# A change to a kernel

A Trainium2 kernel in Tile for eight cores. Each change is traced through the code before it is run; then its result is given, and at the end why.

## The inputs

From the reference program:

~~~python
kernel_name = 'mk_seq_preln_d1_jaxref_r4_dba53b'
~~~

The reference program's inputs, by name, type and shape, before any split over the cores:

~~~text
L0_attn_hidden_states: bfloat16 [8, 1024, 256]
L0_attn_cos: bfloat16 [256, 16]
L0_attn_sin: bfloat16 [256, 16]
L0_attn_wq: bfloat16 [256, 256]
L0_attn_bq: bfloat16 [256]
L0_attn_wk: bfloat16 [256, 256]
L0_attn_wv: bfloat16 [256, 256]
L0_attn_bv: bfloat16 [256]
L0_attn_wo: bfloat16 [256, 256]
L0_attn_bo: bfloat16 [256]
L0_ffn_gate_w: bfloat16 [16, 256]
L0_ffn_Wg: bfloat16 [16, 512, 256]
L0_ffn_Wu: bfloat16 [16, 512, 256]
L0_ffn_Wd: bfloat16 [16, 256, 512]
L0_ffn_Ws_g: bfloat16 [512, 256]
L0_ffn_Ws_u: bfloat16 [512, 256]
L0_ffn_Ws_d: bfloat16 [256, 512]
~~~

## The kernel

This version passes the check below. Lines that stand in the diff are not repeated here, as marked.

~~~python
from concourse import mybir
import concourse.bass as bass
from concourse.kernels.custom_comms.mesh import tile_mesh_allgather_device
BF = mybir.dt.bfloat16
F32 = mybir.dt.float32
I32 = mybir.dt.int32
AF = mybir.ActivationFunctionType
OP = mybir.AluOpType
AX = mybir.AxisListType
PSUM = bass.MemoryType.PSUM
ALL = [list(range(8))]
EPS = 1e-5
# ... lines 13 to 18 stand in the diff
def kernel(tc, ins, outs):
    nc = tc.nc
    x_in = ins["L0_attn_hidden_states"]
    wtp_ = tc.tile_pool(name="wtp", bufs=1)
    wtp = wtp_.__enter__()
    const = tc.tile_pool(name="const", bufs=1)
    cp = const.__enter__()
    atc_ = tc.tile_pool(name="atc", bufs=1)
    ac = atc_.__enter__()
# ... lines 28 to 80 stand in the diff
    x1 = cp.tile([128, NT, 256], F32, name="x1")
    h2 = cp.tile([128, NT, 256], BF, name="h2")
# ... lines 83 to 88 stand in the diff
            for k in range(2):
                nc.sync.dma_start(dst[:, k, e0:e0 + n, :].rearrange("p e f -> p (e f)"), src[:, k * 128:(k + 1) * 128], transpose=True)
        for k in range(4):
            nc.sync.dma_start(wTd[:, k, e0:e0 + n, :].rearrange("p e f -> p (e f)"), wd[:, k * 128:(k + 1) * 128], transpose=True)
    def layernorm(pool, src, t0, n, tag):
        st_ = pool.tile([128, n, 6], F32, name=f"st_{tag}", tag=f"st{n}")
        mv = pool.tile([128, n, 2], F32, name=f"mv_{tag}", tag=f"mv{n}")
        for i in range(n):
            nc.vector.bn_stats(st_[:, i, :], src[:, t0 + i, :])
            nc.vector.bn_aggr(mv[:, i, :], st_[:, i, :])
        rs = pool.tile([128, n], F32, name=f"rs_{tag}", tag=f"rs{n}")
        nc.scalar.activation(rs[:], mv[:, :, 1], AF.Ln, bias=epsb[:])
        nc.scalar.activation(rs[:], rs[:], AF.Exp, scale=-0.5)
        return mv, rs
    tri = cp.tile([128, 128], BF, name="tri")
    onesb = cp.tile([128, 128], BF, name="onesb")
    iot = cp.tile([128, 128], BF, name="iot")
    grp = cp.tile([128, 8, 16], BF, name="grp")
    jp1 = cp.tile([128, 1], F32, name="jp1")
    def routing_consts():
        nc.gpsimd.memset(tri[:], 1.0)
        nc.gpsimd.affine_select(out=tri[:], in_=tri[:], compare_op=OP.is_ge, fill=0.0, base=0,
                                pattern=[[1, 128]], channel_multiplier=-1)
        nc.gpsimd.memset(onesb[:], 1.0)
        iot_i = ac.tile([128, 128], I32, name="iot_i")
        nc.gpsimd.iota(iot_i[:], pattern=[[1, 128]], base=1, channel_multiplier=0)
        nc.gpsimd.tensor_copy(iot[:], iot_i[:])
        grp1 = ac.tile([128, 16], F32, name="grp1")
        nc.vector.tensor_reduce(grp1[:], idf[:].rearrange("p (j e) -> p e j", e=16), AX.X, OP.add)
        nc.gpsimd.tensor_copy(grp[:], grp1[:].unsqueeze(1).broadcast_to([128, 8, 16]))
        jw_i = ac.tile([128, 8, 16], I32, name="jw_i")
        nc.gpsimd.iota(jw_i[:], pattern=[[1, 8], [0, 16]], base=1, channel_multiplier=0)
        jw = ac.tile([128, 128], F32, name="jw")
        nc.gpsimd.tensor_copy(jw[:], jw_i[:].rearrange("p j e -> p (j e)"))
        nc.gpsimd.tensor_tensor(jw[:], jw[:], idf[:], op=OP.mult)
        nc.vector.tensor_reduce(jp1[:], jw[:], AX.X, OP.add)
    with tc.tile_pool(name="att", bufs=1) as ap_, tc.tile_pool(name="pp", bufs=4) as ppool, \
            tc.tile_pool(name="wk", bufs=2) as wk, tc.tile_pool(name="wk1", bufs=1) as wk1, \
            tc.tile_pool(name="sc", bufs=2, space=PSUM) as scp, \
            tc.tile_pool(name="avp", bufs=1, space=PSUM) as avp, \
            tc.tile_pool(name="misc", bufs=1, space=PSUM) as mp:
        def misc(dt=F32):
            return mp.tile([128, 512 if dt == F32 else 1024], dt, name="m_f" if dt == F32 else "m_b", tag="m")
        xn = ap_.tile([128, NT, 256], BF, name="xn")
        xT = ap_.tile([128, 2, 1024], BF, name="xT")
        qT = [ap_.tile([128, 1024], BF, name=f"qT{g}") for g in range(4)]
# ... lines 135 to 149 stand in the diff
                nc.vector.tensor_copy(xT[:, 1, hf * 512:(hf + 1) * 512], tp[:, 512:1024])
            else:
                nc.vector.tensor_copy(xT[:, :, hf * 512:(hf + 1) * 512], tp[:].rearrange("p (k n) -> p k n", k=2))
        def proj_mm(ps, nm, g, hf):
# ... lines 154 to 274 stand in the diff
                while n and queue:
                    (g, kt, h), p, i = queue.pop(0)
                    n -= 1
                    if kt == 0 and h == 0:
                        cur[g] = avp.tile([128, 512], F32, name="av", tag="av")
                    o = cur[g]
# ... lines 281 to 291 stand in the diff
                v = tr[:, 0:512].rearrange("p (q h d) -> p q h d", q=4, h=4)
                rc = wk.tile([128, 4, 4, 1], F32, name="rc", tag="rc")
                nc.vector.reciprocal(rc[:], v[:, :, :, 16:17])
                nc.vector.tensor_tensor(att[:, qh * 4:qh * 4 + 4, g * 64:(g + 1) * 64].rearrange("p q (h d) -> p q h d", d=16),
                                        v[:, :, :, 0:16], rc[:].broadcast_to([128, 4, 4, 16]), op=OP.mult)
            n3 = (len(tiles) + 2) // 3
            for T in range(n3):
                part = tiles[3 * T:3 * T + 3]
                s = scp.tile([128, 3, 512], F32, name="s", tag="s")
                for i, (g, kt, h) in enumerate(part):
                    nc.tensor.matmul(s[:, i, :], lhsT=kT[g][h * 32:h * 32 + 32, kt * 128:(kt + 1) * 128],
                                     rhs=qT[g][h * 32:h * 32 + 32, qh * 512:(qh + 1) * 512], start=True, stop=True)
                p = ppool.tile([128, 3, 512], BF, name="p", tag="p")
# ... lines 305 to 327 stand in the diff
            tc.tile_pool(name="psB", bufs=1, space=PSUM) as pb:
        whl = mo.tile([128, NT, 16, 2], BF, name="whl")
        nc.gpsimd.tensor_copy(whl[:, :, :, 0], st[:])
        nc.gpsimd.tensor_tensor(whl[:, :, :, 1], st[:], whl[:, :, :, 0], op=OP.subtract)
        srp_ = tc.tile_pool(name="srp", bufs=1)
        srp = srp_.__enter__()
        st8 = srp.tile([128, NT, 8, 16], F32, name="st8")
        nc.vector.tensor_copy(st8[:], st[:].unsqueeze(2).broadcast_to([128, NT, 8, 16]))
        se = srp.tile([128, 1024], F32, name="se")
        for hf in range(2):
            sep = pa.tile([128, 512], F32, name="sep", tag="x")
            for i in range(4):
                nc.tensor.transpose(sep[:, i * 128:(i + 1) * 128], st8[:, hf * 4 + i].rearrange("p j e -> p (j e)"), idf[:])
            nc.scalar.copy(se[:, hf * 512:(hf + 1) * 512], sep[:])
        rm = mo.tile([128, 1], F32, name="rm")
        nc.vector.tensor_reduce(rm[:], se[:], AX.X, OP.max)
        stepw = mo.tile([128, SEARCH], F32, name="stepw")
        for i in range(SEARCH):
            nc.vector.tensor_scalar(stepw[:, i:i + 1], rm[:], 1.001 * 9.0 ** -(i + 1), None, op0=OP.mult)
        lo = mo.tile([128, 1], F32, name="lo0")
        nc.vector.memset(lo[:], 0.0)
        junk = srp.tile([128, 1024], BF, name="junk")
        x2 = x1
        def ffn_gu(e, rhs_of_k, n):
            hT = mw.tile([128, 4, 128], BF, name="hT", tag="hT")
            gp = pa.tile([128, 4, 128], F32, name="gp", tag="gp")
            up = pa.tile([128, 4, 128], F32, name="up", tag="up")
            for ft in range(4):
                for dst, j in ((gp, 0), (up, 1)):
                    for k in range(2):
                        nc.tensor.matmul(dst[:, ft, :], lhsT=(wTg, wTu)[j][:, k, e, ft * 128:ft * 128 + 128],
                                         rhs=rhs_of_k(k), start=(k == 0), stop=(k == 1))
            gg = mw.tile([128, 4, 128], BF, name="gg", tag="gg")
            nc.scalar.activation(gg[:], gp[:], AF.Gelu)
            nc.vector.tensor_tensor(hT[:], gg[:], up[:], op=OP.mult)
            return hT
        def ffn_down(e, hT, ps):
# ... lines 365 to 371 stand in the diff
        for i in range(SEARCH):
            thr = mw.tile([128, 1], F32, name="thr", tag="thr")
            nc.vector.scalar_tensor_tensor(thr[:], jp1[:], stepw[:, i:i + 1], lo[:], op0=OP.mult, op1=OP.add)
            cnt = mw.tile([128, 1], F32, name="cnt", tag="cnt")
            nc.vector.tensor_scalar(junk[:], se[:], thr[:], None, op0=OP.is_ge, op1=OP.add, accum_out=cnt[:])
            ind = mw.tile([128, 1], BF, name="ind", tag="ind")
            nc.vector.tensor_scalar(ind[:], cnt[:], CAP - 0.5, None, op0=OP.is_ge)
            nn = pb.tile([128, 1], F32, name="nn", tag="sp")
            nc.tensor.matmul(nn[:], lhsT=grp[:].rearrange("p j e -> p (j e)"), rhs=ind[:], start=True, stop=True)
            lo2 = mw.tile([128, 1], F32, name="lo2", tag="lo2")
            nc.vector.scalar_tensor_tensor(lo2[:], nn[:], stepw[:, i:i + 1], lo[:], op0=OP.mult, op1=OP.add)
            lo = lo2
            if i < 8:
                shared(i)
        tb = mo.tile([16, 128], F32, name="tb")
        nc.vector.tensor_copy(tb[:], lo[0:16, :].broadcast_to([16, 128]))
        tps = pb.tile([128, 16], F32, name="tps", tag="sp")
        nc.tensor.transpose(tps[:], tb[:], idf[0:16, 0:16])
        mask = mo.tile([128, NT, 16], BF, name="mask")
        nc.vector.tensor_tensor(mask[:], st[:], tps[:].unsqueeze(1).broadcast_to([128, NT, 16]), op=OP.is_ge)
        csm = pa.tile([128, NT, 16], F32, name="csm", tag="x")
        nc.tensor.matmul(csm[:].rearrange("p t e -> p (t e)"), lhsT=tri[:], rhs=mask[:].rearrange("p t e -> p (t e)"),
                         start=True, stop=False, skip_group_check=True)
        for t in range(NT - 1):
            nc.tensor.matmul(csm[:, t + 1:, :], lhsT=onesb[:], rhs=mask[:, t:t + 1, :].broadcast_to([128, NT - 1 - t, 16]),
                             start=False, stop=(t == NT - 2), skip_group_check=True)
        slot = mo.tile([128, NT, 16], F32, name="slot")
        nc.vector.tensor_tensor(slot[:], csm[:], mask[:], op=OP.mult)
        srp_.__exit__(None, None, None)
        exq_ = tc.tile_pool(name="exq", bufs=1)
        exq = exq_.__enter__()
        selT = exq.tile([128, NE, 1024], BF, name="selT")
        eo = exq.tile([128, NE, 256], BF, name="eo")
        for e in range(NE):
            sel = mw.tile([128, NT, 128], BF, name="sel", tag="sel")
            for t in range(NT):
                eng = nc.gpsimd if t in (3, 7) else nc.vector
                eng.tensor_scalar(sel[:, t, :], iot[:], slot[:, t, e:e + 1], None, op0=OP.is_equal)
            xp = pa.tile([128, 512], F32, name="xp", tag="x")
            for k in range(2):
                for t in range(NT):
                    nc.tensor.matmul(xp[:, k * 128:(k + 1) * 128], lhsT=h2[:, t, k * 128:(k + 1) * 128], rhs=sel[:, t, :],
                                     start=(t == 0), stop=(t == NT - 1))
            for t in range(NT):
                nc.tensor.matmul(xp[:, 256:258], lhsT=sel[:, t, :], rhs=whl[:, t, e, :], start=(t == 0), stop=(t == NT - 1))
            xk = mw.tile([128, 2, 128], BF, name="xk", tag="xk")
            nc.scalar.copy(xk[:].rearrange("p k n -> p (k n)"), xp[:, 0:256])
            wc = mw.tile([128, 1], F32, name="wc", tag="wc")
            nc.vector.tensor_reduce(wc[:], xp[:, 256:258], AX.X, OP.add)
            sp = pb.tile([128, 1024], BF, name="sp", tag="sp")
            for t in range(NT):
                nc.tensor.transpose(sp[:, t * 128:(t + 1) * 128], sel[:, t, :], idb[:])
            nc.vector.tensor_copy(selT[:, e, :], sp[:])
            hT = ffn_gu(e + 1, lambda k: xk[:, k, :], 128)
            ps = pb.tile([128, 256], F32, name="dp", tag="dp")
            ffn_down(e + 1, hT, ps[:])
            nc.scalar.activation(eo[:, e, :], ps[:], AF.Copy, scale=wc[:])
        y = mo.tile([128, NT, 256], BF, name="y")
        for t in range(NT):
            ps = pa.tile([128, 256], F32, name="yp", tag="x")
            for e in range(NE):
                nc.tensor.matmul(ps[:], lhsT=selT[:, e, t * 128:(t + 1) * 128], rhs=eo[:, e, :], start=(e == 0), stop=(e == NE - 1))
            nc.vector.tensor_tensor(y[:, t, :], ps[:], x2[:, t, :], op=OP.add)
        every = wtp.tile([128, 8, 2048], BF, name="every", offset=0)
        tile_mesh_allgather_device(tc, every[:], y[:].rearrange("p t d -> p (t d)"), "R p f -> S p R f", replica_groups=ALL)
        for r in range(8):
            nc.sync.dma_start(outs[0][r].rearrange("(t p) d -> p t d", p=128), every[:, r, :].rearrange("p (t d) -> p t d", t=NT))
        exq_.__exit__(None, None, None)
    const.__exit__(None, None, None)
    wtp_.__exit__(None, None, None)
~~~

## The check

Each version is built for the chip and then run in the instruction-level simulator with its race detector on. The run must end, and the outputs must be finite and agree with the reference within bounds. A version can fail by a data race, a semaphore race, a deadlock, NaN or inf, wrong values, a read of memory that it has not written, or a refusal by the build. The simulator fills memory that was never written with NaN and refuses most reads of bytes that still belong to an earlier tile. Tile gives a tile its slot at its first write; tiles of one tag take their slots in the order in which the code first writes them, while other ready work may be reordered; a deadlock over slots is found when the kernel is built.

## Change 1, to the kernel above

~~~diff
--- before.py
+++ after.py
@@ -13,6 +13,7 @@
 NT = 8
 NE = 16
 CAP = 128
+SAFE = 60.0
 SEARCH = 9
 def input_shard_spec():
     return {"L0_attn_hidden_states": (("core_a", "core_b", "hbm"), None, None)}
@@ -28,53 +29,66 @@
     nc.scalar.preload_act_table_set("natural_log_exp_and_others")
     x_sb = ac.tile([128, NT, 256], BF, name="x_sb")
     xr = x_in[0].rearrange("(t p) d -> p t d", p=128)
-    for i in range(4):
-        nc.sync.dma_start(x_sb[:, 2 * i:2 * i + 2, :], xr[:, 2 * i:2 * i + 2, :])
-    wraw = {}
-    for nm in ("wk", "wq", "wv", "wo"):
-        t = ac.tile([128, 2, 256], BF, name=f"{nm}_sb")
-        nc.scalar.dma_start(t[:], ins["L0_attn_" + nm][:, :].rearrange("(k p) n -> p k n", p=128))
-        wraw[nm] = t
-    brow = ac.tile([1, 2, 256], BF, name="brow")
-    nc.scalar.dma_start(brow[:, 0, :], ins["L0_attn_bq"][:].unsqueeze(0))
+    wraw = {nm: ac.tile([128, 2, 256], BF, name=f"{nm}_sb") for nm in ("wk", "wq", "wv", "wo")}
+    def load_w(eng, nm):
+        eng.dma_start(wraw[nm][:], ins["L0_attn_" + nm][:, :].rearrange("(k p) n -> p k n", p=128))
+    brow = ac.tile([1, 256], BF, name="brow")
     cs_sb = ac.tile([128, 2, 2, 16], BF, name="cs_sb")
+    bv_bc = ac.tile([128, 256], BF, name="bv_bc")
+    bo_row = ac.tile([1, 256], BF, name="bo_row")
+    gw_sb = ac.tile([16, 256], BF, name="gw_sb")
+    nc.sync.dma_start(x_sb[:, 0:2, :], xr[:, 0:2, :])
+    nc.scalar.dma_start(x_sb[:, 2:4, :], xr[:, 2:4, :])
+    load_w(nc.sync, "wk")
+    load_w(nc.scalar, "wq")
+    nc.gpsimd.dma_start(brow[:], ins["L0_attn_bq"][:].unsqueeze(0))
+    nc.sync.dma_start(x_sb[:, 4:8, :], xr[:, 4:8, :])
+    load_w(nc.sync, "wv")
+    nc.sync.dma_start(bv_bc[:], ins["L0_attn_bv"][:].partition_broadcast(128))
     nc.sync.dma_start(cs_sb[:, 0], ins["L0_attn_cos"][:, :].rearrange("(t p) d -> p t d", p=128))
     nc.sync.dma_start(cs_sb[:, 1], ins["L0_attn_sin"][:, :].rearrange("(t p) d -> p t d", p=128))
-    bv_bc = ac.tile([128, 256], BF, name="bv_bc")
-    nc.sync.dma_start(bv_bc[:], ins["L0_attn_bv"][:].partition_broadcast(128))
-    bo_bc = ac.tile([128, 256], BF, name="bo_bc")
-    nc.sync.dma_start(bo_bc[:], ins["L0_attn_bo"][:].partition_broadcast(128))
-    gw_sb = ac.tile([16, 256], BF, name="gw_sb")
+    load_w(nc.sync, "wo")
+    nc.sync.dma_start(bo_row[:], ins["L0_attn_bo"][:].unsqueeze(0))
     nc.sync.dma_start(gw_sb[:], ins["L0_ffn_gate_w"][:, :])
-    wpad = {}
-    for nm in ("wk", "wq"):
-        wpad[nm] = ac.tile([128, 2, 16, 32], BF, name=f"{nm}_pad")
-        nc.vector.memset(wpad[nm][:], 0.0)
     idf = cp.tile([128, 128], F32, name="idf")
     nc.gpsimd.memset(idf[:], 0.0)
     nc.gpsimd.affine_select(out=idf[:], in_=idf[:], compare_op=OP.not_equal, fill=1.0, base=0,
                             pattern=[[-1, 128]], channel_multiplier=1)
     idb = cp.tile([128, 128], BF, name="idb")
     nc.gpsimd.tensor_copy(idb[:], idf[:])
-    bpad = ac.tile([1, 2, 16, 32], BF, name="bpad")
-    nc.vector.memset(bpad[:], 0.0)
-    nc.vector.memset(bpad[:, 1, :, 16:17], 1.0)
+    epsb = cp.tile([128, 1], F32, name="epsb")
+    nc.vector.memset(epsb[:], EPS)
     one1 = ac.tile([1, 1], BF, name="one1")
     nc.vector.memset(one1[:], 1.0)
-    epsb = cp.tile([128, 1], F32, name="epsb")
-    nc.vector.memset(epsb[:], EPS)
+    wpad = {}
+    for nm in ("wk", "wq"):
+        wpad[nm] = ac.tile([128, 2, 16, 32], BF, name=f"{nm}_pad")
+        nc.vector.memset(wpad[nm][:], 0.0)
+    bpad = ac.tile([1, 20, 32], BF, name="bpad")
+    nc.gpsimd.memset(bpad[:], 0.0)
+    nc.gpsimd.memset(bpad[:, 16:20, 16:17], 1.0)
     vA = ac.tile([128, NT, 16, 32], BF, name="vA")
-    nc.vector.memset(vA[:, :, :, 16:32], 0.0)
-    nc.vector.memset(vA[:, :, :, 16:17], 1.0)
+    nc.gpsimd.memset(vA[:, :, :, 16:32], 0.0)
+    nc.gpsimd.memset(vA[:, :, :, 16:17], 1.0)
     csp = ac.tile([128, 2, 2, 4, 32], BF, name="csp")
-    nc.vector.memset(csp[:, 0], 1.0)
-    nc.vector.memset(csp[:, 1], 0.0)
     rot = ac.tile([128, 4, 32], BF, name="rot")
-    nc.gpsimd.memset(rot[:], 0.0)
-    nc.gpsimd.affine_select(out=rot[:, :, 0:8], in_=rot[:, :, 0:8], compare_op=OP.not_equal, fill=-1.0,
-                            base=-8, pattern=[[-32, 4], [-1, 8]], channel_multiplier=1)
-    nc.gpsimd.affine_select(out=rot[:, :, 8:16], in_=rot[:, :, 8:16], compare_op=OP.not_equal, fill=1.0,
-                            base=0, pattern=[[-32, 4], [-1, 8]], channel_multiplier=1)
+    blk4 = ac.tile([128, 4], BF, name="blk4")
+    def late_consts():
+        nc.gpsimd.memset(rot[:], 0.0)
+        nc.gpsimd.affine_select(out=rot[:, :, 0:8], in_=rot[:, :, 0:8], compare_op=OP.not_equal, fill=-1.0,
+                                base=-8, pattern=[[-32, 4], [-1, 8]], channel_multiplier=1)
+        nc.gpsimd.affine_select(out=rot[:, :, 8:16], in_=rot[:, :, 8:16], compare_op=OP.not_equal, fill=1.0,
+                                base=0, pattern=[[-32, 4], [-1, 8]], channel_multiplier=1)
+        nc.gpsimd.memset(csp[:, 0], 1.0)
+        nc.gpsimd.memset(csp[:, 1], 0.0)
+        for a in range(2):
+            for t in range(2):
+                nc.gpsimd.tensor_copy(csp[:, a, t, :, 0:16], cs_sb[:, a, t, :].unsqueeze(1).broadcast_to([128, 4, 16]))
+        nc.gpsimd.memset(blk4[:], 1.0)
+        nc.gpsimd.affine_select(out=blk4[:], in_=blk4[:], compare_op=OP.is_ge, fill=0.0, base=0,
+                                pattern=[[-32, 4]], channel_multiplier=1)
+        nc.gpsimd.affine_select(out=blk4[:], in_=blk4[:], compare_op=OP.is_ge, fill=0.0, base=31,
+                                pattern=[[32, 4]], channel_multiplier=-1)
     wTg = wtp.tile([128, 2, 17, 512], BF, name="wTg", offset=0)
     wTu = wtp.tile([128, 2, 17, 512], BF, name="wTu", offset=2 * 17 * 1024)
     wTd = wtp.tile([128, 4, 17, 256], BF, name="wTd", offset=4 * 17 * 1024)
@@ -83,6 +97,8 @@
     h2T = cp.tile([128, 2, 1024], BF, name="h2T")
     gwT = cp.tile([128, 2, 16], BF, name="gwT")
     st = cp.tile([128, NT, 16], F32, name="stk")
+    gS = cp.tile([128, 4, 512], BF, name="gS")
+    uS = cp.tile([128, 4, 512], BF, name="uS")
     def load_weights(names, e0, n):
         wg, wu, wd = names
         for dst, src in ((wTg, wg), (wTu, wu)):
@@ -135,15 +151,19 @@
         kT = [ap_.tile([128, 1024], BF, name=f"kT{g}") for g in range(4)]
         bcol = ap_.tile([128, 2, 4], F32, name="bcol")
         csT = ap_.tile([128, 2, 256], BF, name="csT")
-        def ln1(hf, first):
+        nmax = ap_.tile([128, 2, 4, 4], F32, name="nmax")
+        flag = ap_.tile([1, 1], I32, name="flag")
+        att = xn
+        def ln1(hf):
             mv, rs = layernorm(wk, x_sb, hf * 4, 4, f"a{hf}")
             for i in range(4):
                 t = hf * 4 + i
                 nc.vector.tensor_scalar(xn[:, t, :], x_sb[:, t, :], mv[:, i, 0:1], rs[:, i:i + 1],
                                         op0=OP.subtract, op1=OP.mult)
+        def ln1_tr(hf, first=False):
             tp = misc(BF)
-            for i in range(4):
-                for k in range(2):
+            for k in range(2):
+                for i in range(4):
                     nc.tensor.transpose(tp[:, k * 512 + i * 128:k * 512 + (i + 1) * 128], xn[:, hf * 4 + i, k * 128:(k + 1) * 128], idb[:])
             if first:
                 nc.scalar.copy(xT[:, 0, hf * 512:(hf + 1) * 512], tp[:, 0:512])
@@ -154,121 +174,141 @@
             for k in range(2):
                 nc.tensor.matmul(ps, lhsT=wpad[nm][:, k, 4 * g:4 * g + 4, :].rearrange("p h d -> p (h d)"),
                                  rhs=xT[:, k, hf * 512:(hf + 1) * 512], start=(k == 0), stop=(k == 1))
-        def proj(dst, nm, a, g, hf):
+        def proj(g, a, hf):
+            dst, nm = ((qT[g], "wq"), (kT[g], "wk"))[a]
             ps = misc()
             proj_mm(ps[:], nm, g, hf)
             nc.vector.tensor_scalar(dst[:, hf * 512:(hf + 1) * 512], ps[:], bcol[:, a, g:g + 1], None, op0=OP.add)
-        def rope(dst):
-            ps = misc()
-            nc.tensor.matmul(ps[:, 0:256], lhsT=rot[:].rearrange("p h d -> p (h d)"), rhs=dst[:, 768:1024], start=True, stop=True)
-            t1 = wk.tile([128, 256], BF, name="t1", tag="t1")
-            t2 = wk.tile([128, 256], BF, name="t2", tag="t2")
-            nc.vector.tensor_tensor(t1[:], dst[:, 768:1024], csT[:, 0, :], op=OP.mult)
-            nc.vector.tensor_tensor(t2[:], ps[:, 0:256], csT[:, 1, :], op=OP.mult)
-            nc.vector.tensor_tensor(dst[:, 768:1024], t1[:], t2[:], op=OP.add)
-        def project(g):
-            for dst, nm, a in ((kT[g], "wk", 1), (qT[g], "wq", 0)):
-                for hf in range(2):
-                    proj(dst, nm, a, g, hf)
-                rope(dst)
-        def vproj(t):
-            ps = misc()
-            for k in range(2):
-                nc.tensor.matmul(ps[:, 0:256], lhsT=xT[:, k, t * 128:(t + 1) * 128], rhs=wraw["wv"][:, k, :], start=(k == 0), stop=(k == 1))
-            nc.vector.tensor_tensor(vA[:, t, :, 0:16], ps[:, 0:256].rearrange("p (h d) -> p h d", d=16),
-                                    bv_bc[:].rearrange("p (h d) -> p h d", d=16), op=OP.add)
-        nc.vector.tensor_copy(bpad[:, 0, :, 0:16], brow[:, 0, :].rearrange("p (h d) -> p h d", d=16))
-        for nm in ("wk", "wq"):
-            nc.gpsimd.tensor_copy(wpad[nm][:, :, :, 0:16], wraw[nm][:].rearrange("p k (h d) -> p k h d", d=16))
-        m = misc()
-        for a in range(2):
-            for g in range(4):
-                nc.tensor.matmul(m[:, a * 4 + g:a * 4 + g + 1], lhsT=bpad[:, a, 4 * g:4 * g + 4, :].rearrange("p h d -> p (h d)"),
-                                 rhs=one1[:], start=True, stop=True)
-        nc.vector.tensor_copy(bcol[:].rearrange("p a g -> p (a g)"), m[:, 0:8])
-        ln1(0, True)
-        ps0 = scp.tile([128, 3, 512], F32, name="s", tag="s")
-        proj_mm(ps0[:, 0, :], "wk", 0, 0)
-        proj_mm(ps0[:, 1, :], "wq", 0, 0)
-        nc.vector.tensor_scalar(kT[0][:, 0:512], ps0[:, 0, :], bcol[:, 1, 0:1], None, op0=OP.add)
-        nc.scalar.activation(qT[0][:, 0:512], ps0[:, 1, :], AF.Identity, bias=bcol[:, 0, 0:1])
-        def second_half():
-            ln1(1, False)
-            for a in range(2):
-                for t in range(2):
-                    nc.gpsimd.tensor_copy(csp[:, a, t, :, 0:16], cs_sb[:, a, t, :].unsqueeze(1).broadcast_to([128, 4, 16]))
-            proj(kT[0], "wk", 1, 0, 1)
-            proj(qT[0], "wq", 0, 0, 1)
+        def cs_tr():
             mb = misc(BF)
             for a in range(2):
                 for t in range(2):
                     nc.tensor.transpose(mb[:, a * 256 + t * 128:a * 256 + t * 128 + 128],
                                         csp[:, a, t].rearrange("p h d -> p (h d)"), idb[:])
             nc.vector.tensor_copy(csT[:].rearrange("p a n -> p (a n)"), mb[:, 0:512])
-            rope(kT[0])
-            rope(qT[0])
-            for t in range(8):
-                vproj(t)
-        def small_prep():
+        def rope(g, a):
+            dst = (qT, kT)[a][g]
+            ps = misc()
+            nc.tensor.matmul(ps[:, 0:256], lhsT=rot[:].rearrange("p h d -> p (h d)"), rhs=dst[:, 768:1024], start=True, stop=True)
+            t1 = wk.tile([128, 256], BF, name="t1", tag="t1")
+            t2 = wk.tile([128, 256], BF, name="t2", tag="t2")
+            nc.vector.tensor_tensor(t2[:], ps[:, 0:256], csT[:, 1, :], op=OP.mult)
+            nc.vector.tensor_tensor(t1[:], dst[:, 768:1024], csT[:, 0, :], op=OP.mult)
+            nc.vector.tensor_tensor(dst[:, 768:1024], t1[:], t2[:], op=OP.add)
+        def vproj(t0):
+            ps = misc()
+            for i in range(2):
+                for k in range(2):
+                    nc.tensor.matmul(ps[:, i * 256:(i + 1) * 256], lhsT=xT[:, k, (t0 + i) * 128:(t0 + i + 1) * 128], rhs=wraw["wv"][:, k, :],
+                                     start=(k == 0), stop=(k == 1))
+            nc.vector.tensor_tensor(vA[:, t0:t0 + 2, :, 0:16], ps[:].rearrange("p (t h d) -> p t h d", t=2, d=16),
+                                    bv_bc[:].rearrange("p (h d) -> p h d", d=16).unsqueeze(1).broadcast_to([128, 2, 16, 16]), op=OP.add)
+        def gate_prep():
             mb = misc(BF)
             for k in range(2):
                 nc.tensor.transpose(mb[:, k * 16:k * 16 + 16], gw_sb[:, k * 128:(k + 1) * 128], idb[0:16, 0:16])
             nc.vector.tensor_copy(gwT[:].rearrange("p k e -> p (k e)"), mb[:, 0:32])
-        att = xn
-        def post_attn(qh):
-            aT = wk1.tile([128, 2, 512], BF, name="aT", tag="aT")
-            mb = misc(BF)
-            for i in range(4):
-                for k in range(2):
-                    nc.tensor.transpose(mb[:, k * 512 + i * 128:k * 512 + i * 128 + 128],
-                                        att[:, qh * 4 + i, k * 128:(k + 1) * 128], idb[:])
-            nc.vector.tensor_copy(aT[:].rearrange("p k n -> p (k n)"), mb[:])
-            for i2 in range(2):
+        sqs = {}
+        def square(g, a):
+            sq = wk.tile([128, 1024], BF, name="sq", tag="sq")
+            src = (qT, kT)[a][g]
+            nc.gpsimd.tensor_tensor(sq[:], src[:], src[:], op=OP.mult)
+            sqs[(g, a)] = sq
+        def norms(g, a):
+            sq = sqs.pop((g, a))
+            ps = misc()
+            for t in range(8):
+                nc.tensor.matmul(ps[:, t * 4:t * 4 + 4], lhsT=sq[:, t * 128:(t + 1) * 128], rhs=blk4[:], start=True, stop=True)
+            nc.vector.tensor_reduce(nmax[:, a, g, :], ps[:, 0:32].rearrange("p (t h) -> p h t", h=4), AX.X, OP.max)
+        def set_flag():
+            ps = misc()
+            for a in range(2):
+                nc.tensor.transpose(ps[0:16, a * 128:(a + 1) * 128], nmax[:, a].rearrange("p g h -> p (g h)"), idf[:])
+            n2 = wk1.tile([16, 2], F32, name="n2", tag="n2")
+            nc.vector.tensor_reduce(n2[:], ps[0:16, 0:256].rearrange("p (a n) -> p a n", a=2), AX.X, OP.max)
+            pr = wk1.tile([16, 1], F32, name="pr", tag="pr")
+            nc.vector.tensor_tensor(pr[:], n2[:, 0:1], n2[:, 1:2], op=OP.mult)
+            un = wk1.tile([16, 1], BF, name="un", tag="un")
+            nc.vector.tensor_scalar(un[:], pr[:], (4.0 * SAFE) ** 2, None, op0=OP.is_le)
+            ps2 = misc()
+            nc.tensor.matmul(ps2[0:1, 0:1], lhsT=un[:], rhs=one16[:], start=True, stop=True)
+            nc.vector.tensor_copy(flag[:], ps2[0:1, 0:1])
+        one16 = ap_.tile([16, 1], BF, name="one16")
+        nc.gpsimd.memset(one16[:], 1.0)
+        one128 = ap_.tile([1, 128], BF, name="one128")
+        nc.gpsimd.memset(one128[:], 1.0)
+        def post_pieces(qh):
+            h2l = wk1.tile([128, 4, 256], BF, name="h2l", tag="h2l")
+            tl = {}
+            def a_tr():
+                aT = tl["aT"] = wk1.tile([128, 2, 512], BF, name="aT", tag="aT")
+                mb = misc(BF)
+                for i in range(4):
+                    for k in range(2):
+                        nc.tensor.transpose(mb[:, k * 512 + i * 128:k * 512 + i * 128 + 128],
+                                            att[:, qh * 4 + i, k * 128:(k + 1) * 128], idb[:])
+                nc.vector.tensor_copy(aT[:].rearrange("p k n -> p (k n)"), mb[:])
+            def wo(i2):
                 ps = misc()
                 for i in range(2):
                     tt = i2 * 2 + i
                     for k in range(2):
-                        nc.tensor.matmul(ps[:, i * 256:(i + 1) * 256], lhsT=aT[:, k, tt * 128:(tt + 1) * 128],
-                                         rhs=wraw["wo"][:, k, :], start=(k == 0), stop=(k == 1))
+                        nc.tensor.matmul(ps[:, i * 256:(i + 1) * 256], lhsT=tl["aT"][:, k, tt * 128:(tt + 1) * 128],
+                                         rhs=wraw["wo"][:, k, :], start=(k == 0), stop=False)
+                    nc.tensor.matmul(ps[:, i * 256:(i + 1) * 256], lhsT=one128[:], rhs=bo_row[:], start=False, stop=True)
                 t0 = qh * 4 + i2 * 2
                 nc.vector.tensor_tensor(x1[:, t0:t0 + 2, :].rearrange("p t d -> p (t d)"), ps[:],
-                                        x1[:, t0:t0 + 2, :].rearrange("p t d -> p (t d)"), op=OP.add)
-            mv, rs = layernorm(wk, x1, qh * 4, 4, f"b{qh}")
-            h2l = wk1.tile([128, 4, 256], BF, name="h2l", tag="h2l")
-            h2lT = wk1.tile([128, 2, 512], BF, name="h2lT", tag="aT")
-            for i in range(4):
-                t = qh * 4 + i
-                hf = wk.tile([128, 256], F32, name="hf", tag="hf")
-                nc.vector.tensor_scalar(hf[:], x1[:, t, :], mv[:, i, 0:1], rs[:, i:i + 1], op0=OP.subtract, op1=OP.mult)
-                nc.vector.tensor_copy(h2[:, t, :], hf[:])
-                nc.gpsimd.tensor_tensor(h2l[:, i, :], hf[:], h2[:, t, :], op=OP.subtract)
-            for src, so, dst, do in ((h2, qh * 4, h2T, qh * 512), (h2l, 0, h2lT, 0)):
+                                        x_sb[:, t0:t0 + 2, :].rearrange("p t d -> p (t d)"), op=OP.add)
+            def ln2():
+                mv, rs = layernorm(wk, x1, qh * 4, 4, f"b{qh}")
+                for i in range(4):
+                    t = qh * 4 + i
+                    hf = wk.tile([128, 256], F32, name="hf", tag="hf")
+                    nc.vector.tensor_scalar(hf[:], x1[:, t, :], mv[:, i, 0:1], rs[:, i:i + 1], op0=OP.subtract, op1=OP.mult)
+                    nc.vector.tensor_copy(h2[:, t, :], hf[:])
+                    nc.gpsimd.tensor_tensor(h2l[:, i, :], hf[:], h2[:, t, :], op=OP.subtract)
+            def h_tr(src, so, dst, do):
+                if dst is None:
+                    dst = tl["lo"] = wk1.tile([128, 2, 512], BF, name="h2lT", tag="aT")
                 mb = misc(BF)
                 for i in range(4):
                     for k in range(2):
                         nc.tensor.transpose(mb[:, k * 512 + i * 128:k * 512 + i * 128 + 128],
                                             src[:, so + i, k * 128:(k + 1) * 128], idb[:])
                 nc.vector.tensor_copy(dst[:, :, do:do + 512], mb[:].rearrange("p (k n) -> p k n", k=2))
-            ps = misc()
-            lg = ps[:, 0:64].rearrange("p (t e) -> p t e", e=16)
-            for i in range(4):
-                n = 0
-                for src, o in ((h2T, qh * 512), (h2lT, 0)):
-                    for k in range(2):
-                        nc.tensor.matmul(lg[:, i, :], lhsT=src[:, k, o + i * 128:o + (i + 1) * 128], rhs=gwT[:, k, :],
-                                         start=(n == 0), stop=(n == 3))
-                        n += 1
-            sth = st[:, qh * 4:qh * 4 + 4, :]
-            mx = wk.tile([128, 4, 1], F32, name="mx", tag="mx")
-            nc.vector.tensor_reduce(mx[:, :, 0], lg, AX.X, OP.max)
-            nc.vector.tensor_tensor(sth, lg, mx[:].broadcast_to([128, 4, 16]), op=OP.subtract)
-            nc.scalar.activation(sth, sth, AF.Exp)
-            sm = wk.tile([128, 4, 1], F32, name="sm", tag="sm")
-            nc.vector.tensor_reduce(sm[:, :, 0], sth, AX.X, OP.add)
-            nc.vector.reciprocal(sm[:], sm[:])
-            nc.vector.tensor_tensor(sth, sth, sm[:].broadcast_to([128, 4, 16]), op=OP.mult)
-        def attention(qh, groups, side, scp=scp, avp=avp):
-            tiles = [(g, kt, h) for g in groups for kt in range(8) for h in range(4)]
+            def route():
+                ps = misc()
+                lg = ps[:, 0:64].rearrange("p (t e) -> p t e", e=16)
+                for i in range(4):
+                    n = 0
+                    for src, o in ((h2T, qh * 512), (tl["lo"], 0)):
+                        for k in range(2):
+                            nc.tensor.matmul(lg[:, i, :], lhsT=src[:, k, o + i * 128:o + (i + 1) * 128], rhs=gwT[:, k, :],
+                                             start=(n == 0), stop=(n == 3))
+                            n += 1
+                sth = st[:, qh * 4:qh * 4 + 4, :]
+                mx = wk.tile([128, 4, 1], F32, name="mx", tag="mx")
+                nc.vector.tensor_reduce(mx[:, :, 0], lg, AX.X, OP.max)
+                nc.vector.tensor_tensor(sth, lg, mx[:].broadcast_to([128, 4, 16]), op=OP.subtract)
+                nc.scalar.activation(sth, sth, AF.Exp)
+                sm = wk.tile([128, 4, 1], F32, name="sm", tag="sm")
+                nc.vector.tensor_reduce(sm[:, :, 0], sth, AX.X, OP.add)
+                nc.vector.reciprocal(sm[:], sm[:])
+                nc.vector.tensor_tensor(sth, sth, sm[:].broadcast_to([128, 4, 16]), op=OP.mult)
+            return [a_tr, lambda: wo(0), lambda: wo(1), ln2, lambda: h_tr(h2, qh * 4, h2T, qh * 512),
+                    lambda: h_tr(h2l, 0, None, 0), route]
+        def shared_gu(j, ft):
+            ps = misc()
+            for k in range(2):
+                nc.tensor.matmul(ps[:], lhsT=(wTg, wTu)[j][:, k, 0, ft * 128:ft * 128 + 128], rhs=h2T[:, k, 0:512],
+                                 start=(k == 0), stop=(k == 1))
+            nc.vector.tensor_copy((gS, uS)[j][:, ft, :], ps[:])
+        def warm():
+            ps = misc()
+            nc.tensor.matmul(ps[:], lhsT=idb[:], rhs=xT[:, 0, 0:512], start=True, stop=True)
+        tails = []
+        def attention(qh, side, last):
+            tiles = [(g, kt, h) for g in range(4) for kt in range(8) for h in range(4)]
             queue = []
             cur = {}
             def av_step(n):
@@ -281,11 +321,11 @@
                     nc.tensor.matmul(o[h * 32:(h + 1) * 32, :], lhsT=vA[:, kt, 4 * g + h, :], rhs=p[:, i, :],
                                      start=(kt == 0), stop=(kt == 7))
                     if kt == 7 and h == 3:
-                        finish(g, o)
+                        osb = wk.tile([128, 512], BF, name="osb", tag="osb")
+                        nc.vector.tensor_copy(osb[:], o[:])
+                        tails.append(lambda: finish(g, osb))
                         break
-            def finish(g, o):
-                osb = wk.tile([128, 512], BF, name="osb", tag="osb")
-                nc.vector.tensor_copy(osb[:], o[:])
+            def finish(g, osb):
                 tr = misc(BF)
                 for q in range(4):
                     nc.tensor.transpose(tr[:, q * 128:(q + 1) * 128], osb[:, q * 128:(q + 1) * 128], idb[:])
@@ -305,23 +345,94 @@
                 n = len(part)
                 nc.scalar.activation(p[:, 0:n, :], s[:, 0:n, :], AF.Exp, scale=0.25)
                 new = [(x, p, i) for i, x in enumerate(part)]
+                if tails:
+                    tails.pop(0)()
+                    late = True
+                else:
+                    late = False
                 av_step(4)
                 queue.extend(new)
-                for f in side.get(T, ()):
+                fs = side.get(T, ())
+                for f in fs:
                     f()
+                if not fs and not late:
+                    warm()
             while queue:
                 av_step(4)
-        def resid():
-            nc.gpsimd.tensor_tensor(x1[:], x_sb[:], bo_bc[:].unsqueeze(1).broadcast_to([128, NT, 256]), op=OP.add)
-        attention(0, (0, 1), {0: [second_half], 2: [lambda: project(1)], 5: [lambda: project(2)], 9: [lambda: project(3)],
-                              12: [small_prep, resid]})
+            if last:
+                while tails:
+                    tails.pop(0)()
+        def two_halves(side0, extra):
+            attention(0, side0, False)
+            pp = post_pieces(0)
+            at = (4, 6, 7, 8, 14, 16, 18)
+            side1 = {t: [f] for t, f in zip(at, pp)}
+            t = 20
+            for ft in range(4):
+                for j in range(2):
+                    side1[t] = [lambda j=j, ft=ft: shared_gu(j, ft)]
+                    t += 1
+            for t, f in extra.items():
+                side1[t] = [f]
+            attention(1, side1, True)
+            for f in post_pieces(1):
+                f()
+        late_consts()
         load_weights((ins["L0_ffn_Ws_g"][:, :], ins["L0_ffn_Ws_u"][:, :], ins["L0_ffn_Ws_d"][:, :]), 0, 1)
         wflat = [ins["L0_ffn_" + nm][:, :, :].rearrange("e f d -> (e f) d") for nm in ("Wg", "Wu", "Wd")]
         for i in range(4):
             load_weights((wflat[0][i * 2048:(i + 1) * 2048, :], wflat[1][i * 2048:(i + 1) * 2048, :], wflat[2][i * 1024:(i + 1) * 1024, :]), 1 + 4 * i, 4)
-        attention(0, (2, 3), {})
-        attention(1, (0, 1, 2, 3), {3: [lambda: post_attn(0), routing_consts]})
-        post_attn(1)
+        with tc.manual_schedule(engines={mybir.EngineType.PE, mybir.EngineType.DVE}):
+            m = misc()
+            nc.gpsimd.tensor_copy(bpad[:, 0:16, 0:16], brow[:].rearrange("p (h d) -> p h d", d=16))
+            for nm in ("wk", "wq"):
+                nc.gpsimd.tensor_copy(wpad[nm][:, :, :, 0:16], wraw[nm][:].rearrange("p k (h d) -> p k h d", d=16))
+            ln1(0)
+            for a in range(2):
+                for g in range(4):
+                    nc.tensor.matmul(m[:, a * 4 + g:a * 4 + g + 1], lhsT=bpad[:, (16 if a else 4 * g):(20 if a else 4 * g + 4), :].rearrange("p h d -> p (h d)"),
+                                     rhs=one1[:], start=True, stop=True)
+            nc.scalar.copy(bcol[:].rearrange("p a g -> p (a g)"), m[:, 0:8])
+            ln1_tr(0, True)
+            ps0 = scp.tile([128, 3, 512], F32, name="s", tag="s")
+            proj_mm(ps0[:, 0, :], "wk", 0, 0)
+            proj_mm(ps0[:, 1, :], "wq", 0, 0)
+            nc.vector.tensor_scalar(kT[0][:, 0:512], ps0[:, 0, :], bcol[:, 1, 0:1], None, op0=OP.add)
+            nc.scalar.activation(qT[0][:, 0:512], ps0[:, 1, :], AF.Identity, bias=bcol[:, 0, 0:1])
+            ln1(1)
+            Q, K = 0, 1
+            plan = [lambda: vproj(0), lambda: vproj(2), lambda: ln1_tr(1), lambda: proj(0, K, 1), cs_tr, lambda: vproj(4),
+                    lambda: rope(0, K), lambda: vproj(6), lambda: proj(1, K, 0), lambda: proj(1, Q, 0), lambda: proj(1, K, 1),
+                    lambda: proj(2, K, 0), lambda: rope(1, K), lambda: proj(2, Q, 0), lambda: proj(2, K, 1),
+                    lambda: proj(3, K, 0), lambda: rope(2, K), lambda: proj(3, Q, 0), lambda: proj(3, K, 1),
+                    lambda: proj(0, Q, 1), lambda: rope(3, K), lambda: proj(1, Q, 1), lambda: rope(0, Q), lambda: proj(2, Q, 1),
+                    lambda: rope(1, Q), lambda: proj(3, Q, 1), lambda: rope(2, Q), gate_prep, lambda: rope(3, Q)]
+            side0 = {t: [f] for t, f in enumerate(plan)}
+            def at(t, f):
+                side0.setdefault(t, []).append(f)
+            seq = [(g, K) for g in range(4)] + [(g, Q) for g in range(4)]
+            for (g, a), ts, tn in zip(seq, (12, 18, 29, 30, 32, 34, 36, 37), (29, 30, 32, 34, 36, 37, 39, 41)):
+                at(tn, lambda g=g, a=a: norms(g, a))
+                at(ts, lambda g=g, a=a: square(g, a))
+            two_halves(side0, {2: set_flag, 30: routing_consts})
+        safe = nc.values_load(flag[0:1, 0:1], min_val=0, max_val=16)
+        with tc.If(safe < 16):
+            for g in range(4):
+                for qt in range(8):
+                    aug = wk.tile([128, 4, 32], BF, name="aug", tag="aug")
+                    nc.vector.memset(aug[:], 0.0)
+                    for h in range(4):
+                        s = scp.tile([128, 3, 512], F32, name="s", tag="s")
+                        for kh in range(2):
+                            nc.tensor.matmul(s[:, kh, :], lhsT=qT[g][h * 32:h * 32 + 32, qt * 128:(qt + 1) * 128],
+                                             rhs=kT[g][h * 32:h * 32 + 32, kh * 512:(kh + 1) * 512], start=True, stop=True)
+                        rmx = wk.tile([128, 1], F32, name="rmx", tag="rmx")
+                        nc.vector.tensor_reduce(rmx[:], s[:, 0:2, :].rearrange("p a n -> p (a n)"), AX.X, OP.max)
+                        nc.vector.tensor_scalar(aug[:, h, 16:17], rmx[:], -1.0, None, op0=OP.mult)
+                    mb = misc(BF)
+                    nc.tensor.transpose(mb[:, 0:128], aug[:].rearrange("p h d -> p (h d)"), idb[:])
+                    nc.vector.tensor_tensor(qT[g][:, qt * 128:(qt + 1) * 128], qT[g][:, qt * 128:(qt + 1) * 128], mb[:, 0:128], op=OP.add)
+            two_halves({}, {})
     atc_.__exit__(None, None, None)
     with tc.tile_pool(name="moe", bufs=1) as mo, tc.tile_pool(name="mw", bufs=2) as mw, \
             tc.tile_pool(name="psA", bufs=2, space=PSUM) as pa, \
@@ -365,7 +476,13 @@
             for fk in range(4):
                 nc.tensor.matmul(ps, lhsT=hT[:, fk, :], rhs=wTd[:, fk, e, :], start=(fk == 0), stop=(fk == 3))
         def shared(t):
-            hT = ffn_gu(0, lambda k: h2T[:, k, t * 128:(t + 1) * 128], 128)
+            if t < 4:
+                hT = mw.tile([128, 4, 128], BF, name="hT", tag="hT")
+                gg = mw.tile([128, 4, 128], BF, name="gg", tag="gg")
+                nc.scalar.activation(gg[:], gS[:, :, t * 128:(t + 1) * 128], AF.Gelu)
+                nc.vector.tensor_tensor(hT[:], gg[:], uS[:, :, t * 128:(t + 1) * 128], op=OP.mult)
+            else:
+                hT = ffn_gu(0, lambda k: h2T[:, k, t * 128:(t + 1) * 128], 128)
             ps = pb.tile([128, 256], F32, name="dp", tag="dp")
             ffn_down(0, hT, ps[:])
             nc.vector.tensor_tensor(x2[:, t, :], ps[:], x1[:, t, :], op=OP.add)
~~~

### Trace

1. The diff, hunk by hunk.
 - Constants: `SAFE = 60.0`.
 - Prologue: DMAs spread over sync, scalar and gpsimd; `brow` becomes `[1,256]`; `bo_row` replaces `bo_bc`; `bpad` is `[1,20,32]`; `blk4` is new; `rot`/`csp` move into `late_consts`.
 - `cp` gains `gS`, `uS`, 4096 B per partition each.
 - `att` pool: `nmax`, `flag`, `one16`, `one128`; `att = xn` moves up; `ln1` splits.
 - Helpers: `proj`, `rope`, `vproj`, `square`, `norms`, `set_flag`, `post_pieces`, `shared_gu`, `warm`, on tags `m`, `sq`, `aT`, `h2l`.
 - `attention` covers four groups; `tails` defers `finish`; `side` lists work per step.
 - Manual PE and DVE order, `values_load`, and an `If` that repeats both halves.
 - MoE: `shared(t)` for t < 4 reads `gS`/`uS`.

2. Prologue producers. `bpad[:, 0:16, 0:16]` is filled from `brow` on gpsimd after the memset; `bpad[:, 16:20, 16:17]` is 1. For a = 1 the slice 16:20 is four heads of 32, so `bcol[:, 1, g]` is 1 on rows 16, 48, 80, 112. `m` takes eight one-column matmuls, each with `start=True`; clearing bits leaves finished columns' data, as the Trainium skill's PSUM page states. `nc.scalar.copy(bcol...)` reads PSUM, legal for ScalarE. `rot`, `csp`, `blk4` are read only after the printed `late_consts()` call, which sits before the manual block. Every renamed buffer has its writer.

3. Does a score step read `kT` or `qT` too early? There are 128 tiles, so `n3` = 130 // 3 = 43, T = 0..42; side work follows the scores of its T.
 - Group 0: kt = 4 is index 16, first at T = 5; `proj(0, K, 1)` runs at T = 3, its xT half at T = 2. kt = 6 is index 24, T = 8; `rope(0, K)` is at T = 6, after `cs_tr` at 4.
 - Group 1: index 32 is in T = 10; `proj(1,K,0)` is at 8, `proj(1,Q,0)` at 9. Index 48 is T = 16, written at 10; index 56 is T = 18, roped at 12.
 - Group 2 starts at index 64, T = 21; its inputs are at 11 and 13, roped at 16. Group 3 starts at T = 32; inputs at 15, 17, 18, 20.
 The query halves for qh = 1 end with `rope(3, Q)` at T = 28. No early read.

4. `vA` before AV. `av_step(4)` precedes `queue.extend(new)`, so tiles of T are consumed at T + 1. kt = 0 at T = 1, `vproj(0)` at T = 0. kt = 2 is index 8, pushed at 2, used at 3, `vproj(2)` at 1. kt = 4: pushed 5, used 6, `vproj(4)` at 5. kt = 6: pushed 8, used 9, `vproj(6)` at 7. Closed in order.

5. Can `sq` (two slots) lock? The plan appends each norm before the later square of the same T. T = 12 and 18: squares 0 and 1. T = 29: `norms(0,K)`, then square 2. T = 30: norm 1, square 3. T = 37: `norms(1,Q)`, then `square(3,Q)`. T = 39 and 41: the last norms, below 43. At most two are live, and each release is issued on PE ahead of the next need.

6. Do the `tails` lambdas bind late? `tails.append(lambda: finish(g, osb))` captures names of one `av_step` call, which breaks at once, so they cannot change. `finish` belongs to its own `attention` call and keeps its qh. The tail of group 3 from qh = 0 pops at T = 0 of attention 1, and `a_tr` reads `att` at T = 4. In attention 1, `if last` drains the list before `post_pieces(1)`. `finish` writes `xn` blocks 0 to 3 only after `ln1_tr(0)` read them; blocks 4 to 7 were read at T = 2.

7. Fixed PE and DVE order with one `m` bank and one `av` bank: is there a cycle? Every `misc()` writer is followed in program order by its reader before the next `misc()` writer; `warm` has no reader. `nc.vector.tensor_copy(osb[:], o[:])` is issued before the next group's first AV matmul. `hf` slot 0 returns after gpsimd's subtraction for i = 0, which depends only on earlier work. `aT`, then `h2lT` on the same tag: last `wo` at T = 7, `h2lT` written at 16, read at 18. No waits point forward. PSUM: 2·3 + 1 + 1 = 8 banks.

8. Arithmetic. `wo` chains k = 0 (start), k = 1, then `one128` × `bo_row` (stop) before the next half starts, so the bias is added once and `x_sb` supplies the residual; `x1` is not read beforehand. Norms: `(4.0 * SAFE) ** 2` bounds |q||k| by 240, scores by 60 after 0.25, and exp(60) ≈ 1e26 is finite in bf16 and fp32. `un` holds 16 ones when safe, so `flag` is 16. `nmax` is complete at T = 41; `set_flag` follows at T = 2 of attention 1. Values stay finite.

9. The `If` body. Rows 16 of `kT` are 1 and of `qT` 0, so adding the transposed `aug` subtracts the row maximum. The repeat reads `x_sb`, `vA`, `wraw["wo"]`, `bo_row`, all still held, and recomputes `x1`, `h2`, `st`, `gS`, `uS`. `s[:, 0:2]` is written before it is reduced. Either branch gives consistent data.

10. Space, in bytes, rounded to 32 per tile. wtp 3·34816 = 104448. const 27008. atc 26880. att 26080. pp 4·3072 = 12288. wk 2·5696 = 11392. wk1 4192. The sum is 212288; 208 KiB is 212992, which the Trainium skill's SBUF page gives approximately as the usable size. It fits by a few hundred bytes, a thin margin. The later MoE phase drops atc and att and has tens of KiB free.

11. MoE. `shared(t)` for t < 4 reads columns t·128 of `gS`, `uS`, written for tokens 0..511 at T = 20..27 from `h2T[:, k, 0:512]`, ready at T = 14. Both are in `cp`, which outlives `atc`. `hT` and `gg` keep shape and tag. Rounding gate and up to bf16 is a small loss.

12. Weighing: no fault met. The riskiest new accesses are the step-scheduled reads of `kT`, closed by the plan positions `proj(0, K, 1)` at 3 and `rope(0, K)` at 6. The residual doubts are the tight space sum and the register load that feeds `tc.If`, whose builder behaviour is not printed. The forecast is a pass.

Verdict before the run: it passes the check (chance of passing: 77 in 100).

### Result

The version passed the check.

## Why change 1 passed

A near version read memory that it had not written, or went out of bounds:

~~~text
concourse.bass_interp.WorkerFailure: Worker process crashed during simulation: 1 (exit code 1), 2 (exit code 1), 3 (exit code 1), 4 (exit code 1), 5 (exit code 1), 6 (exit code 1), 7 (exit code 1), 8 (exit code 1)
Worker 1 raised RuntimeError: Attempt to read data for sbuf tensor vA_145 (id: 23) accessed memory that's partially uninitialized
(The other workers' errors are in this exception's `raised`, and on stderr.)
~~~

From that version to this one:

~~~diff
--- before.py
+++ after.py
@@ -402,6 +402,6 @@
             ln1(1)
             Q, K = 0, 1
-            plan = [lambda: vproj(0), lambda: ln1_tr(1), lambda: proj(0, K, 1), lambda: vproj(2), cs_tr, lambda: rope(0, K),
-                    lambda: vproj(4), lambda: proj(1, K, 0), lambda: proj(1, Q, 0), lambda: vproj(6), lambda: proj(1, K, 1),
+            plan = [lambda: vproj(0), lambda: vproj(2), lambda: ln1_tr(1), lambda: proj(0, K, 1), cs_tr, lambda: vproj(4),
+                    lambda: rope(0, K), lambda: vproj(6), lambda: proj(1, K, 0), lambda: proj(1, Q, 0), lambda: proj(1, K, 1),
                     lambda: proj(2, K, 0), lambda: rope(1, K), lambda: proj(2, Q, 0), lambda: proj(2, K, 1),
                     lambda: proj(3, K, 0), lambda: rope(2, K), lambda: proj(3, Q, 0), lambda: proj(3, K, 1),
~~~

The easiest place to break was the read of `vA` by the AV matmuls. The `vproj` calls, which the earlier version made all at step 0 in `second_half`, are now spread over the loop's steps as side work. At step T the order is scores, `av_step(4)`, `queue.extend(new)`, then `side`. Three tiles enter per step and up to four leave, so throughout group 0 step T multiplies the tiles pushed at T − 1. Tile 8, the first with kt = 2, is pushed at T = 2 and read at T = 3. Tile 16 (kt = 4) is read at 6, and tile 24 (kt = 6) at 9.

The line that keeps this right is the reordered `plan`: `vproj(2)` is at 1, `vproj(4)` at 5 and `vproj(6)` at 7. The near version had them at 3, 6 and 9, the very steps of those reads but after `av_step(4)`, so each write came one position too late in the code. Its message says the data read from `vA_145` is "partially uninitialized". That fits: columns 16 to 31 of each head had been set by memset, columns 0 to 15 not. The message names no instruction; by the code's order the first such read is kt = 2 at T = 3, since `vproj(0)` had filled kt = 0 and 1.

The deciding rule comes from the code's order together with the check's rule on unwritten memory: a semaphore wait that Tile adds by itself can order a read after an earlier write, but not after one that the code writes later.

On a chip. No chip run of this version is shown, and a pass in the simulator leaves that open.

The trace in hindsight. The forecast was right. Step 4 decided it: pushes at 2, 5 and 8, reads at 3, 6 and 9, writes at 1, 5 and 7, all recounted and correct. Step 4's general rule that tiles of T are consumed at T + 1 is too wide: the `break` after a group's last tile leaves tile 32, pushed at T = 10, to T = 12. That does no harm, because `vA` is complete at T = 7 and the rule holds for all of group 0. Recounted as well: the plan positions of step 3, the `sq` order of step 5, 8 PSUM banks, and the sum of 212288 bytes, a few hundred below about 208 KiB.

Step 12 named the `kT` reads as riskiest; the near version failed on `vA`, where `vproj(4)` leads its read by one step. The pass settles the doubts on space and on building `values_load` with `tc.If`. Whether the test's inputs made the `If` body execute is not shown, so step 9's branch may be not run.

To carry over. When producers are moved into a software-pipelined loop as side work, find for each block the step of its first read and the order of read and side work within a step; the producer must stand at an earlier step than the read if side work comes last.
